# A change to a kernel

A Trainium2 kernel in Tile for eight cores. Each change is traced through the code before it is run; then its result is given, and at the end why.

## The inputs

From the reference program:

~~~python
kernel_name = 'mk_conv_attn_hybrid_d2_conv_nhwc256_r2_bd814d'
~~~

The reference program's inputs, by name, type and shape, before any split over the cores:

~~~text
x: bfloat16 [4, 32, 32, 128]
L0_conv_Wq: bfloat16 [128, 128]
L0_conv_Wk: bfloat16 [128, 128]
L0_conv_Wv: bfloat16 [128, 128]
L0_conv_w_lr: bfloat16 [128]
L0_conv_w_forget: bfloat16 [128]
L0_conv_w_eta: bfloat16 [128]
L0_conv_w1_0: bfloat16 [128, 256]
L0_conv_w2_0: bfloat16 [256, 128]
L0_conv_w1_1: bfloat16 [128, 256]
L0_conv_w2_1: bfloat16 [256, 128]
L1_attn_Wt: bfloat16 [128, 32]
L1_attn_Wx: bfloat16 [128, 32]
L1_attn_bh: bfloat16 [32]
L1_attn_Wa: bfloat16 [32, 1]
L1_attn_ba: bfloat16 [1]
L1_ffn_Wr: bfloat16 [128, 8]
L1_ffn_br: bfloat16 [8]
L1_ffn_ln_g: bfloat16 [8, 128]
L1_ffn_ln_b: bfloat16 [8, 128]
L1_ffn_W1: bfloat16 [8, 128, 512]
L1_ffn_b1: bfloat16 [8, 512]
L1_ffn_W2: bfloat16 [8, 512, 128]
L1_ffn_b2: bfloat16 [8, 128]
~~~

## The kernel

This version passes the check below. Parts that the changes do not touch are left out, as marked.

~~~python
import math
import ml_dtypes
import numpy as np
import concourse.bass as bass
from concourse import mybir
AF = mybir.ActivationFunctionType
ALU = mybir.AluOpType
AX = mybir.AxisListType
BF = mybir.dt.bfloat16
F32 = mybir.dt.float32
PSUM = bass.MemoryType.PSUM
GC1 = math.sqrt(2.0 / math.pi)
GA = 0.044715
NT = 32
# ... lines 15 to 17 left out
def _consts():
# ... lines 19 to 30 left out
    band = ((p[:, None] <= s[None, :]) & (s[None, :] <= p[:, None] + 31)).astype(np.float32)
# ... lines 32 to 41 left out
def kernel(tc, ins, outs):
    nc = tc.nc
    pe, ve, ac, gp, sp = nc.tensor, nc.vector, nc.scalar, nc.gpsimd, nc.sync
    half = nc.partition_id() % 2
    half_ve = half
# ... lines 47 to 53 stand in the diff
        n = in_.shape[0]
        if e not in ph_:
            ph_[e] = cst.tile([128, 8], F32, name="pw%d" % len(ph_))
            gp.memset(ph_[e][:], e)
        if pre is not None:
            ve.tensor_scalar(out, in_, pre[0], None, pre[1])
            in_ = out
        gp.tensor_tensor(out, in_, ph_[e][0:n, 0 : in_.shape[1]], ALU.pow)
    def mm(out, lhsT, rhs, start, stop, skip=False):
        return pe.matmul(out, lhsT, rhs, start=start, stop=stop, skip_group_check=skip)
    with tc.tile_pool(name="cst", bufs=1) as cst:
        eyef = cst.tile([128, 128], F32, name="eyef")
        eyeb = cst.tile([128, 128], BF, name="eyeb")
        band = cst.tile([128, 160], BF, name="band")
# ... lines 68 to 74 stand in the diff
        wq = cst.tile([128, 128], BF, name="wq")
        wv = cst.tile([128, 128], BF, name="wv")
        w10 = cst.tile([128, 256], BF, name="w10")
        a_w = cst.tile([128, 2, 128], BF, name="a_w")
# ... lines 79 to 81 left out
        dum = cst.tile([1, 4], F32, name="dum")
        ve.memset(dum[:], 0.0)
        ac.activation(dum[0:1, 0:1], dum[0:1, 1:2], AF.Gelu_apprx_tanh)
        sp.dma_start(out=xall[:, 0:4, :], in_=xv[:, 0:4, :])
        ac.dma_start(out=xall[:, 4:8, :], in_=xv[:, 4:8, :])
        gp.dma_start(out=eyeb[:], in_=cb_d[:, 0:128])
        sp.dma_start(out=g4[:], in_=cf_d[:, 0:128])
        ac.dma_start(out=wkx[:, 0:128], in_=ins["L0_conv_Wk"][:, :])
        for i, n in enumerate(("L0_conv_w_lr", "L0_conv_w_forget", "L0_conv_w_eta")):
            (sp, ac, gp)[i].dma_start(out=wkx[:, 128 + i : 129 + i], in_=ins[n].rearrange("(a b) -> a b", b=1))
        sp.dma_start(out=lg[:].rearrange("p a b -> p (a b)"), in_=cf_d[:, 128:640])
        ac.dma_start(out=wv[:], in_=ins["L0_conv_Wv"][:, :])
        sp.dma_start(out=ind[:].rearrange("p a b -> p (a b)"), in_=cf_d[:, 640:896])
        sp.dma_start(out=w10[:], in_=ins["L0_conv_w1_0"][:, :])
        sp.dma_start(out=a_w[:], in_=ins["L0_conv_w2_0"].rearrange("(c p) d -> p c d", p=128))
# ... lines 97 to 103 stand in the diff
        bh4 = cst.tile([128, 1], BF, name="bh4")
        wabd = cst.tile([128, 4], BF, name="wabd")
        w1 = cst.tile([128, 8, 512], BF, name="w1")
        w2 = cst.tile([128, 8, 4, 128], BF, name="w2")
        wr_b = cst.tile([128, 8], BF, name="wr_b")
        br_b = cst.tile([1, 8], BF, name="br_b")
        lngb = cst.tile([8, 2, 128], BF, name="lngb")
        b1r = cst.tile([32, 128], BF, name="b1r")
        b2r = cst.tile([8, 128], BF, name="b2r")
        onesr = cst.tile([1, 128], BF, name="onesr")
        gp.memset(wabd[:], 0.0)
        gp.memset(onesr[:], 1.0)
        loads = []
        ld = lambda o, i: loads.append((o, i))
        ld(xwin[:, 1:4, :], xf[bass.ds(half * 512 + 112, 384), :].rearrange("(g p) c -> p g c", p=128))
        ld(xwin[0:16, 0, :], xf[bass.ds(half * 496, 16), :])
        ld(xwin[16:128, 0, :], xf[bass.ds(half * 512, 112), :])
        ld(xwin[0:16, 4, :], xf[bass.ds(half * 512 + 496, 16), :])
        ld(xwin[16:32, 4, :], xf[bass.ds(half * 496 + 512, 16), :])
        ld(wq[:], ins["L0_conv_Wq"][:, :])
        ld(lngb[:, 0, :], ins["L1_ffn_ln_g"][:, :])
        ld(lngb[:, 1, :], ins["L1_ffn_ln_b"][:, :])
        ld(b1r[:], ins["L1_ffn_b1"].rearrange("e (c p) -> (e c) p", p=128))
# ... lines 127 to 134 stand in the diff
            ld(wabd[32 * g : 32 * g + 32, g : g + 1], ins["L1_attn_Wa"][:, :])
        ld(wr_b[:], ins["L1_ffn_Wr"][:, :])
        ld(br_b[:], ins["L1_ffn_br"].rearrange("(a b) -> a b", a=1))
        ld(b2r[:], ins["L1_ffn_b2"][:, :])
        for o, i in loads[0:6]:
            sp.dma_start(out=o, in_=i)
        del loads[0:6]
        for e in range(8):
            ld(w1[:, e, :], ins["L1_ffn_W1"][e, :, :])
            ld(w2[:, e, :, :], ins["L1_ffn_W2"][e, :, :].rearrange("(c p) d -> p c d", p=128))
# ... lines 145 to 149 left out
        gnsb = cst.tile([128, 2], F32, name="gnsb")
        coef = lambda n, w=32: cst.tile([128, w], F32, name=n)
        sT, omf, eta, bt, b2, rb, rb2, soe, ooe = (coef(n) for n in ("sT", "omf", "eta", "bt", "b2", "rb", "rb2", "soe", "ooe"))
        al, bpre = coef("al", 33), coef("bpre", 33)
        kbT = cst.tile([128, 1024], BF, name="kbT")
# ... lines 155 to 161 stand in the diff
        bT = cst.tile([128, 8], BF, name="bT")
        ks31 = cst.tile([64, 128], BF, name="ks31")
        qtok = cst.tile([128, 5, 128], BF, name="qtok")
        v32 = lambda t: t[:].rearrange("p (t i) -> p t i", i=32)
        bc = lambda c, a, n: c[:, a : a + n, None].to_broadcast([128, n, 32])
        with tc.tile_pool(name="su", bufs=1) as su, tc.tile_pool(name="sups", bufs=1, space=PSUM) as sups:
            st = su.tile([128, 2, 6], F32, name="st")
            pxt = []
            for h in range(2):
                p = sups.tile([128, 512], BF, name="pxt%d" % h)
                for j in range(4):
                    pe.transpose(p[:, 128 * j : 128 * j + 128], xall[:, 4 * h + j, :], eyeb[:])
                ve.bn_stats(st[:, h, :], p[:])
                pxt.append(p)
            mv = su.tile([128, 2], F32, name="mv")
# ... lines 177 to 281 left out
            wn = [128, 128, 128, 128, 32]
# ... lines 283 to 305 left out
        ET = mybir.EngineType
        with (
            tc.tile_pool(name="sc", bufs=1) as sc,
            tc.tile_pool(name="scps", bufs=1, space=PSUM) as scps,
            tc.manual_schedule(engines={ET.PE, ET.Activation, ET.DVE, ET.Pool}),
        ):
            gc = sc.tile([128, 8, 1024], BF, name="gc")
            hist = sc.tile([128, 8, 256], BF, name="hist")
            def tk(shape):
                return scps.tile(shape, F32, name="tk", tag="tk", bufs=3)
            def glp_piece(b):
# ... lines 317 to 322 left out
                def fin():
                    for c in range(2):
                        rw = slice(32 * c, 32 * c + 32)
# ... lines 326 to 350 left out
            A, B, D = a_w[:], b_w[:], d_w[:]
# ... lines 352 to 363 left out
            def pa_prefetch(pa, t):
# ... lines 365 to 369 left out
                for j in range(nh):
                    rows = 32 * ((t - 2) % 4 + 1) if j == nh - 1 else 128
# ... lines 372 to 375 left out
            def st_(shape, name, dt=BF, bufs=2):
                return sc.tile(shape, dt, name=name, tag=name, bufs=bufs)
# ... lines 378 to 388 left out
            U = {"A": flat(A), "B": B, "D": flat(D)}
            us = sc.tile([128, 256], F32, name="us", tag="us", bufs=2)
            ve.tensor_scalar(us[:], U["D"], ooe[:, 0:1], None, ALU.mult)
            vD = None
            for t in range(NT):
                tok = slice(32 * t, 32 * t + 32)
                last = t == NT - 1
                rs_ = (t + 1) % 8 == 0
# ... lines 397 to 402 left out
                p1 = scps.tile([128, 32], F32, name="ph", tag="ph", bufs=1)
# ... lines 404 to 406 left out
                h1 = st_([128, 32], "h1")
# ... lines 408 to 416 left out
                if last:
# ... lines 418 to 421 left out
                    fpre = sc.tile([128, 256], F32, name="fpre")
# ... lines 423 to 434 left out
                g1 = st_([128, 64], "g1")
# ... lines 436 to 441 left out
                p2 = scps.tile([128, 32], F32, name="ph", tag="ph", bufs=1)
# ... lines 443 to 475 left out
                p3 = scps.tile([128, 32], F32, name="ph", tag="ph", bufs=1)
# ... lines 477 to 503 left out
                td = tk([32, 128])
                mm(td[:], dh1[:], eyeb[:], True, True)
                dh1t = st_([32, 128], "dh1t")
                ac.activation(dh1t[:], td[:], AF.Copy)
                da0 = st_([64, 128], "da0", BF, 4)
                ve.tensor_tensor(da0[:], pd0[:], d0t[:], ALU.mult)
                for o, i in loads[2 * t : 2 * t + 2] if t < NT - 1 else loads[2 * t :]:
                    sp.dma_start(out=o, in_=i)
                for c in range(0 if last else 2):
                    sp.dma_start(
                        out=hist[32 * (t % 4) : 32 * (t % 4) + 32, t // 4, 128 * c : 128 * c + 128],
# ... lines 515 to 526 stand in the diff
                    mm(pgd[:, 128 * c : 128 * c + 128], gdh[:, 128 * c : 128 * c + 128], gdh[:, 256:384], True, True)
                for f in pre[len(pre) - late :] if late else []:
                    f()
# ... lines 530 to 552 stand in the diff
                tail = {}
                if not last:
                    if vD is None:
                        nvD = vds
                    else:
                        nvD = st_([128, 256], "vD", F32)
                        gp.tensor_tensor(nvD[:], vD[:], vds[:], ALU.add)
                    if rs_:
                        sc_ = st_([128, 256], "vD", F32)
                        gp.tensor_scalar(sc_[:], nvD[:], bpre[:, t + 1 : t + 2], 0.0, ALU.mult, ALU.add)
                        nvD = sc_
                    vD = nvD
                    us = st_([128, 256], "us", F32)
                    gp.tensor_scalar(us[:], new["D"][:], ooe[:, t + 1 : t + 2], 0.0, ALU.mult, ALU.add)
                    gp.tensor_tensor(us[:], us[:], vD[:], ALU.add)
                    for f in pool_extra[0:1]:
                        f()
                    del pool_extra[0:1]
                    if t == 10:
# ... lines 572 to 577 stand in the diff
                            mm(p[:, 256 * i + 128 * c : 256 * i + 128 * c + 128], new[n][:, 128 * c : 128 * c + 128], eyeb[:], True, True)
                    DT = st_([128, 256], "DT")
                    def Dtr(hold=hold, tr=tr):
                        hold["D"] = tk([128, 256])
                        tr(hold["D"], "D", 0)
                    def DTc(DT=DT, hold=hold, t=t, rs_=rs_):
                        if rs_:
                            ac.activation(DT[:], hold["D"][:], AF.Copy)
                        else:
                            ac.activation(DT[:], hold["D"][:], AF.Copy, scale=b2[:, t + 1 : t + 2])
# ... lines 588 to 590 left out
                    def Btr(tr=tr, hold=hold):
                        tr(hold["p"], "B", 1)
                    ABn = st_([128, 2, 256], "ABT")
                    def ABTc(ABn=ABn, hold=hold):
                        ac.activation(ABn[:].rearrange("p a b -> p (a b)"), hold["p"][:], AF.Copy)
# ... lines 596 to 599 left out
                        npiece += 1
                    pa = npa
                U = new
# ... lines 603 to 668 stand in the diff
                    mm(p[:], W[:, 128 * c : 128 * c + 128], src[:, a:b], True, True)
                    ac.activation(g[:, c, a:b], p[:], AF.Gelu_apprx_tanh)
            return g
# ... lines 672 to 745 stand in the diff
        def hadd(eng, r0, n):
            dst = sub_ap(H, r0 * (R + 1), [[R + 1, n], [32, 5], [1, 32]])
# ... lines 748 to 899 stand in the diff
~~~

## The check

Each version is built for the chip and then run in the instruction-level simulator with its race detector on. The run must end, and the outputs must be finite and agree with the reference within bounds. A version can fail by a data race, a semaphore race, a deadlock, NaN or inf, wrong values, a read of memory that it has not written, or a refusal by the build. The simulator fills memory that was never written with NaN and refuses most reads of bytes that still belong to an earlier tile. Tile gives a tile its slot at its first write; tiles of one tag take their slots in the order in which the code first writes them, while other ready work may be reordered; a deadlock over slots is found when the kernel is built.

## Change 1, to the kernel above

~~~diff
--- before.py
+++ after.py
@@ -47,7 +47,11 @@
     cf_np, cb_np, mk_np = _consts()
     cf_d = nc.inline_tensor(cf_np, "constf")
     cb_d = nc.inline_tensor(cb_np, "constb")
-    mk_d = nc.inline_tensor(mk_np, "constm")
+    mk_d = nc.inline_tensor(mk_np.astype(ml_dtypes.bfloat16), "constm")
+    hm_np = np.zeros((64, 2), np.float32)
+    hm_np[0:32, 0] = 1.0
+    hm_np[32:64, 1] = 1.0
+    hm_d = nc.inline_tensor(hm_np, "consth")
     xf = ins["x"].rearrange("b h w c -> (b h w) c")
     ph_ = {}
     def powr(out, in_, pre, e):
@@ -68,7 +72,7 @@
         g4 = cst.tile([128, 128], F32, name="g4")
         lg = cst.tile([128, 4, 128], F32, name="lg")
         ind = cst.tile([128, 8, 32], F32, name="ind")
-        maskt = cst.tile([128, 32, 4], F32, name="maskt")
+        maskt = cst.tile([128, 32, 4], BF, name="maskt")
         xall = cst.tile([128, 8, 128], BF, name="xall")
         xv = xf.rearrange("(j p) c -> p j c", p=128)
         wkx = cst.tile([128, 131], BF, name="wkx")
@@ -97,7 +101,8 @@
         sp.dma_start(out=b_w[:], in_=ins["L0_conv_w1_1"][:, :])
         sp.dma_start(out=d_w[:], in_=ins["L0_conv_w2_1"].rearrange("(c p) d -> p c d", p=128))
         gp.memset(glp[:], 0.0)
-        xown = cst.tile([128, 4, 128], BF, name="xown")
+        xown = cst.tile([128, 2, 2, 128], BF, name="xown")
+        xnat = cst.tile([128, 4, 128], BF, name="xnat")
         xwin = cst.tile([128, 5, 128], BF, name="xwin")
         wt4 = cst.tile([128, 32], BF, name="wt4")
         wx4 = cst.tile([128, 32], BF, name="wx4")
@@ -127,8 +132,12 @@
         ld(eyef[:], cf_d[:, 896:1024])
         ld(band[:], cb_d[:, 128:288])
         ld(maskt[:].rearrange("p a b -> p (a b)"), mk_d[bass.ds(half, 1), :, :].rearrange("a p f -> (a p) f"))
-        ld(xown[:], xf[bass.ds(half * 512, 512), :].rearrange("(p g) c -> p g c", g=4))
+        ld(xnat[:], xf[bass.ds(half * 512, 512), :].rearrange("(g p) c -> p g c", p=128))
+        for h in range(2):
+            ld(xown[:, h, :, :], xf[bass.ds(half * 512 + 256 * h, 256), :].rearrange("(p g) c -> p g c", g=2))
         ld(wt4[:], ins["L1_attn_Wt"][:, :])
+        hm = cst.tile([64, 1], F32, name="hm")
+        ld(hm[:], hm_d[:, bass.ds(half, 1)])
         ld(wx4[:], ins["L1_attn_Wx"][:, :])
         for g in range(4):
             ld(bh4[32 * g : 32 * g + 32, :], ins["L1_attn_bh"].rearrange("(a b) -> a b", b=1))
@@ -155,7 +164,7 @@
         kvbT = cst.tile([128, 1024], BF, name="kvbT")
         cc_ = cst.tile([128, 8, 32], F32, name="cc")
         c2 = cst.tile([128, 8, 32], F32, name="c2")
-        fw = cst.tile([128, 4, 256], BF, name="fw")
+        mine = [cst.tile([128, 2, 128], BF, name="mine%d" % i) for i in range(2)]
         fws = cst.tile([128, 4, 256], BF, name="fws")
         w1g = cst.tile([128, 8, 512], BF, name="w1g")
         gT = cst.tile([128, 8], F32, name="gT")
@@ -515,12 +524,16 @@
                         in_=da0[32 * c : 32 * c + 32, :],
                     )
                 new = {n: st_([128, 256], "w" + n) for n in "ABD"}
+                hc = bass.ds(half * 128, 128)
                 def upd(v, name):
                     w = new[name]
+                    if last:
+                        i = "0ABD".index(name)
+                        ve.scalar_tensor_tensor(w[:, 0:128], U[name][:, hc], ooe[:, t : t + 1], v[:, hc], ALU.mult, ALU.add)
+                        ve.tensor_scalar(mine[i // 2][:, i % 2, :], w[:, 0:128], bpre[:, 32:33], None, ALU.mult)
+                        return
                     ve.scalar_tensor_tensor(w[:], U[name], ooe[:, t : t + 1], v, ALU.mult, ALU.add)
-                    if last:
-                        ve.tensor_scalar(fw[:, 1 + "AB".index(name), :], w[:], bpre[:, 32:33], None, ALU.mult)
-                    elif rs_:
+                    if rs_:
                         ve.tensor_scalar(w[:], w[:], bpre[:, t + 1 : t + 2], None, ALU.mult)
                 pgd = tk([128, 256])
                 for c in range(2):
@@ -530,23 +543,24 @@
                 for c in range(2):
                     mm(vA[:, 128 * c : 128 * c + 128], g0t[:, 128 * c : 128 * c + 128], dh1t[:], t == 0 and c == 0, False, True)
                 upd(vA, "A")
-                vds = st_([128, 256], "vds", F32)
-                ac.activation(vds[:], pgd[:], AF.Copy)
-                gp.tensor_tensor(new["D"][:], us[:], vds[:], ALU.add)
-                if last:
-                    gp.tensor_scalar(fw[:, 3, :], new["D"][:], bpre[:, 32:33], 0.0, ALU.mult, ALU.add)
-                elif rs_:
+                if not last:
+                    vds = st_([128, 256], "vds", F32)
+                    ac.activation(vds[:], pgd[:], AF.Copy)
+                    gp.tensor_tensor(new["D"][:], us[:], vds[:], ALU.add)
+                if rs_ and not last:
                     gp.tensor_scalar(new["D"][:], new["D"][:], bpre[:, t + 1 : t + 2], 0.0, ALU.mult, ALU.add)
                 if last:
-                    for c in range(2):
-                        pfl = tk([128, 128])
-                        mm(pfl[:], ks31[32 * c : 32 * c + 32, :], da0[32 * c : 32 * c + 32, :], True, True)
-                        cs = slice(128 * c, 128 * c + 128)
-                        ve.tensor_tensor(fw[:, 0, cs], fpre[:, cs], pfl[:], ALU.add)
+                    pfl = tk([128, 128])
+                    mm(pfl[:], ks31[:], da0[:], True, True)
+                    ve.tensor_tensor(mine[0][:, 0, :], fpre[:, hc], pfl[:], ALU.add)
                 if not last:
                     mm(npa[:], da0[:], glp[:, t + 1].rearrange("p a b -> p (a b)"), False, True, True)
                 mm(vB, gdh[:, 384:512], hd[:], t == 0, False, True)
                 upd(vB, "B")
+                if last:
+                    wD = new["D"]
+                    ve.tensor_tensor(wD[:, 0:128], us[:, hc], pgd[:, hc], ALU.add)
+                    ve.tensor_scalar(mine[1][:, 1, :], wD[:, 0:128], bpre[:, 32:33], None, ALU.mult)
                 if rs_ and not last:
                     for v in (vA, vB):
                         ac.activation(v, v, AF.Copy, scale=bpre[:, t + 1 : t + 2])
@@ -572,6 +586,8 @@
                         gp.tensor_tensor(ks[:], ktok[:], cc_[:, :, 31:32].to_broadcast([128, 8, 128]), ALU.mult)
                         for c in range(2):
                             sp.dma_start(out=ks31[32 * c : 32 * c + 32, :], in_=ks[96:128, 7, :])
+                    if t == 14:
+                        gp.tensor_scalar(ks31[:], ks31[:], hm[:, 0:1], 0.0, ALU.mult, ALU.add)
                     hold = {}
                     def tr(p, n, i, new=new):
                         for c in range(2):
@@ -603,66 +619,94 @@
         rest(tc, nc, locals())
 def rest(tc, nc, L):
     pe, ve, ac, gp, sp = nc.tensor, nc.vector, nc.scalar, nc.gpsimd, nc.sync
+    ET = mybir.EngineType
     powr = L["powr"]
     mm, ins, outs, cst = L["mm"], L["ins"], L["outs"], L["cst"]
-    eyeb, eyef, fw, fws, gnsb = L["eyeb"], L["eyef"], L["fw"], L["fws"], L["gnsb"]
-    xown, xwin, wq = L["xown"], L["xwin"], L["wq"]
+    eyeb, eyef, mine, fws = L["eyeb"], L["eyef"], L["mine"], L["fws"]
+    xown, xnat, xwin = L["xown"], L["xnat"], L["xwin"]
+    w1, w1g, w2, gT, bT, dum = L["w1"], L["w1g"], L["w2"], L["gT"], L["bT"], L["dum"]
     NW = 544
-    with tc.tile_pool(name="r", bufs=1) as r, tc.tile_pool(name="rps", bufs=1, space=PSUM) as rps:
+    wn = [128, 128, 128, 128, 32]
+    f3 = lambda t: t.rearrange("p a b -> p (a b)")
+    with (
+        tc.tile_pool(name="r", bufs=1) as r,
+        tc.tile_pool(name="rps", bufs=1, space=PSUM) as rps,
+        tc.manual_schedule(engines={ET.PE}),
+    ):
         big = lambda shape=(128, 512), dt=F32: rps.tile(list(shape), dt, name="big", tag="big", bufs=4)
-        acc_ = lambda shape=(128, 512), dt=F32: rps.tile(list(shape), dt, name="acc_", tag="acc_", bufs=4)
-        f3 = lambda t: t.rearrange("p a b -> p (a b)")
-        mine = r.tile([128, 512], BF, name="mine")
-        every = r.tile([128, 8, 512], BF, name="every")
-        ve.tensor_copy(mine[:], f3(fw[:])[:, bass.ds(L["half_ve"] * 512, 512)])
-        wn = [128, 128, 128, 128, 32]
-        qtok = L["qtok"]
-        lngb, b1r, w1, w1g, gT, bT = L["lngb"], L["b1r"], L["w1"], L["w1g"], L["gT"], L["bT"]
+        acc_ = lambda shape=(128, 512), dt=F32: rps.tile(list(shape), dt, name="acc_", tag="acc_", bufs=3)
+        one = lambda shape=(128, 512), dt=F32: rps.tile(list(shape), dt, name="one", tag="one", bufs=1)
+        sb = lambda shape, name, dt=F32: r.tile(shape, dt, name=name)
+        every = [sb([128, 8, 2, 128], "every%d" % i, BF) for i in range(2)]
+        with tc.collective(replica_groups=[list(range(8))], shared_outs=[every[0][:], every[1][:]], sems=2) as col:
+            for i in range(2):
+                col.remote_dma_broadcast_einops(
+                    every[i][:].rearrange("p r a b -> p r (a b)"),
+                    f3(mine[i][:]),
+                    remote_sem=col.sems[i],
+                    repeat="R p f -> S p R f",
+                )
+            for i in range(2):
+                col.wait_inc(col.sems[i], 16, acquire=[every[i][:]])
         pgb = big([128, 2, 8], BF)
         for i in range(2):
-            pe.transpose(pgb[:, i, :], lngb[:, i, :], eyeb[0:8, 0:8])
+            pe.transpose(pgb[:, i, :], L["lngb"][:, i, :], eyeb[0:8, 0:8])
         ve.tensor_copy(gT[:], pgb[:, 0, :])
         ve.tensor_copy(bT[:], pgb[:, 1, :])
-        pb1 = big([128, 32], BF)
-        pe.transpose(pb1[:], b1r[:], eyeb[0:32, 0:32])
-        b1s = r.tile([128, 32], F32, name="b1s")
-        ve.tensor_copy(b1s[:], pb1[:])
         pqT = big([128, 1024], BF)
         for w in range(5):
             n = wn[w]
-            pe.transpose(pqT[:, 128 * w : 128 * w + n], qtok[0:n, w, :], eyeb[0:n, 0:n])
-        qT = r.tile([128, NW], BF, name="qT")
+            pe.transpose(pqT[:, 128 * w : 128 * w + n], L["qtok"][0:n, w, :], eyeb[0:n, 0:n])
+        qT = sb([128, NW], "qT", BF)
         ac.activation(qT[:], pqT[:, 0:NW], AF.Copy)
+        pb1 = big([128, 32], BF)
+        pe.transpose(pb1[:], L["b1r"][:], eyeb[0:32, 0:32])
+        b1s = sb([128, 32], "b1s")
+        ve.tensor_copy(b1s[:], pb1[:])
+        pbr = big([128, 8])
+        mm(pbr[:], L["onesr"][:], L["br_b"][:], True, True)
+        brs = sb([128, 8], "brs")
+        ve.tensor_copy(brs[:], pbr[:])
+        qeye = sb([128, 128], "qeye", BF)
+        ve.tensor_scalar(qeye[:], eyeb[:], 0.25, None, ALU.mult)
+        pXa = one([128, 2, 128])
+        pXb = acc_([128, 3, 128])
+        pN = [acc_([128, 2, 128]) for _ in range(2)]
+        pX = [pXa[:, 0, :], pXa[:, 1, :], pXb[:, 0, :], pXb[:, 1, :], pXb[0:32, 2, :]]
+        for w in range(5):
+            n = wn[w]
+            mm(pX[w], eyeb[0:n, 0:n], xwin[0:n, w, :], w in (0, 2), False, True)
+        for g in range(4):
+            mm(pN[g // 2][:, g % 2, :], eyeb[:], xnat[:, g, :], g % 2 == 0, False, True)
+        pbb = big([128, 32])
+        for e in range(8):
+            for c in range(4):
+                mm(pbb[:, 4 * e + c : 4 * e + c + 1], w1[:, e, 128 * c : 128 * c + 128], bT[:, e : e + 1], True, True)
+        b1f = sb([128, 32], "b1f")
+        ve.tensor_tensor(b1f[:], pbb[:], b1s[:], ALU.add)
         for e in range(8):
             ve.tensor_scalar(w1g[:, e, :], w1[:, e, :], gT[:, e : e + 1], None, ALU.mult)
-        wrf = r.tile([128, 8], F32, name="wrf")
+        wrf = sb([128, 8], "wrf")
         gp.tensor_copy(wrf[:], L["wr_b"][:])
-        pbr = big([128, 8])
-        mm(pbr[:], L["onesr"][:], L["br_b"][:], True, True)
-        brs = r.tile([128, 8], F32, name="brs")
-        ve.tensor_copy(brs[:], pbr[:])
-        qp = r.tile([128, 192], BF, name="qp")
+        qp = sb([128, 192], "qp", BF)
         gp.memset(qp[:], 0.0)
-        mv = r.tile([128, 5, 2], F32, name="mv2")
-        ve.memset(mv[:], 1.0)
-        qeye = r.tile([128, 128], BF, name="qeye")
-        ve.tensor_scalar(qeye[:], eyeb[:], 0.25, None, ALU.mult)
-        with tc.collective(replica_groups=[list(range(8))], shared_outs=[every[:]], sems=1) as col:
-            (recv,) = col.sems
-            col.remote_dma_broadcast_einops(every[:], mine[:], remote_sem=recv, repeat="R p f -> S p R f")
-            col.wait_inc(recv, 16, acquire=[every[:]])
+        mv = sb([128, 5, 2], "mv2")
+        gp.memset(mv[:], 1.0)
+        warm = big()
+        for i in range(8):
+            mm(warm[:], eyeb[:], w1[:, i % 8, :], True, True)
         def mean(i, eng):
-            pm = big([128, 256])
+            pm = big([128, 2, 128])
             for b in range(4):
-                mm(pm[:], qeye[:], every[:, 2 * b + i // 2, 256 * (i % 2) : 256 * (i % 2) + 256], b == 0, b == 3)
+                mm(pm[:], qeye[:], every[i // 2][:, 2 * b : 2 * b + 2, i % 2, :], b == 0, b == 3)
             if eng is ac:
-                ac.activation(fws[:, i, :], pm[:], AF.Copy)
+                ac.activation(fws[:, i, :], f3(pm[:]), AF.Copy)
             else:
-                ve.tensor_copy(fws[:, i, :], pm[:])
+                ve.tensor_copy(fws[:, i, :], f3(pm[:]))
             return fws[:, i, :]
         splits = [(0, 272), (272, 544)]
         def mlp_up(W, src, name):
-            g = r.tile([128, 2, NW], BF, name=name)
+            g = sb([128, 2, NW], name, BF)
             for a, b in splits:
                 for c in range(2):
                     p = big([128, 272])
@@ -672,74 +716,74 @@
         W10 = mean(0, ac)
         A = mean(1, ve)
         g0 = mlp_up(W10, qT, "mg0")
-        B = mean(2, ve)
-        h1 = r.tile([128, NW], BF, name="mh1")
+        h1 = sb([128, NW], "mh1", BF)
+        ph = []
         for a, b in splits:
             p = big([128, 272])
             mm(p[:], eyeb[:], qT[:, a:b], True, False)
+            ph.append(p)
+        B = mean(2, ve)
+        for (a, b), p in zip(splits, ph):
             for c in range(2):
                 mm(p[:], A[:, 128 * c : 128 * c + 128], g0[:, c, a:b], False, c == 1)
             ve.tensor_copy(h1[:, a:b], p[:])
         D = mean(3, ve)
         g1 = mlp_up(B, h1, "mg1")
-        dum = L["dum"]
         ac.activation(dum[0:1, 0:1], g1[0:1, 1, NW - 1 : NW], AF.Exp)
-        pX = acc_([128, 4, 128])
-        pX4 = acc_([32, 128])
-        pO = [acc_([128, 2, 128]) for _ in range(2)]
-        def tok_sum(dst, a, n, lhs_x, x_in, first, close):
-            mm(dst, lhs_x, x_in, first, False, True)
-            mm(dst, h1[:, a], eyeb[:], False, False, True)
+        wcol = [slice(128 * w, 128 * w + wn[w]) for w in range(5)]
+        ncol = [slice(16 + 128 * g, 144 + 128 * g) for g in range(4)]
+        for w in range(5):
+            mm(pX[w], h1[:, wcol[w]], eyeb[:], False, False, True)
+        for g in range(4):
+            mm(pN[g // 2][:, g % 2, :], h1[:, ncol[g]], eyeb[:], False, False, True)
+        dcol = lambda c: D[:, 128 * c : 128 * c + 128]
+        for w in range(5):
             for c in range(2):
-                mm(dst, g1[:, c, a], D[:, 128 * c : 128 * c + 128], False, close and c == 1, True)
-        for w in range(5):
-            n = wn[w]
-            dst = pX[:, w, :] if w < 4 else pX4[:]
-            tok_sum(dst, slice(128 * w, 128 * w + n), n, eyeb[0:n, 0:n], xwin[0:n, w, :], w in (0, 4), True)
+                mm(pX[w], g1[:, c, wcol[w]], dcol(c), False, c == 1, True)
         for g in range(4):
-            tok_sum(pO[g // 2][:, g % 2, :], slice(16 + g, 528, 4), 128, eyeb[:], xown[:, g, :], g % 2 == 0, False)
-        xlw = r.tile([128, 5, 128], BF, name="xlw")
-        st = r.tile([128, 5, 6], F32, name="st2")
-        rsd = r.tile([128, 5], F32, name="rsd")
-        nmr = r.tile([128, 5], F32, name="nmr")
-        pxl = big([128, 1024], BF)
-        for w in range(5):
-            n = wn[w]
-            src = pX[:, w, :] if w < 4 else pX4[:]
-            ve.bn_stats(st[0:n, w, :], src)
-        for w in range(5):
-            ve.bn_aggr(mv[0 : wn[w], w, :], st[0 : wn[w], w, :])
-        powr(rsd[:], f3(mv[:, :, 1:2]), (1e-5, ALU.add), -0.5)
-        ve.scalar_tensor_tensor(nmr[:], f3(mv[:, :, 0:1]), -1.0, rsd[:], ALU.mult, ALU.mult)
-        for w in range(5):
-            n = wn[w]
-            src = pX[:, w, :] if w < 4 else pX4[:]
-            if w in (1, 3):
-                ac.activation(xlw[0:n, w, :], src, AF.Identity, bias=nmr[0:n, w : w + 1], scale=rsd[0:n, w : w + 1])
+            for c in range(2):
+                mm(pN[g // 2][:, g % 2, :], g1[:, c, ncol[g]], dcol(c), False, False, True)
+        xlw = sb([128, 5, 128], "xlw", BF)
+        st = sb([128, 5, 6], "st2")
+        rsd = sb([128, 5], "rsd")
+        nmr = sb([128, 5], "nmr")
+        xlT = sb([128, NW], "xlT", BF)
+        for ws in ((0, 1), (2, 3, 4)):
+            for w in ws:
+                ve.bn_stats(st[0 : wn[w], w, :], pX[w])
+            for w in ws:
+                ve.bn_aggr(mv[0 : wn[w], w, :], st[0 : wn[w], w, :])
+            s = slice(ws[0], ws[-1] + 1)
+            powr(rsd[:, s], f3(mv[:, s, 1:2]), (1e-5, ALU.add), -0.5)
+        for ws in ((0, 1), (2, 3, 4)):
+            s = slice(ws[0], ws[-1] + 1)
+            ve.scalar_tensor_tensor(nmr[:, s], f3(mv[:, s, 0:1]), -1.0, rsd[:, s], ALU.mult, ALU.mult)
+            pxl = big([128, 1024], BF)
+            for w in ws:
+                n = wn[w]
+                if w in (1, 3):
+                    ac.activation(xlw[0:n, w, :], pX[w], AF.Identity, bias=nmr[0:n, w : w + 1], scale=rsd[0:n, w : w + 1])
+                else:
+                    ve.tensor_scalar(xlw[0:n, w, :], pX[w], mv[0:n, w, 0:1], rsd[0:n, w : w + 1], ALU.subtract, ALU.mult)
+                pe.transpose(pxl[:, 128 * w : 128 * w + n], xlw[0:n, w, :], eyeb[0:n, 0:n])
+            if ws[0] == 0:
+                ac.activation(xlT[:, 0:256], pxl[:, 0:256], AF.Copy)
             else:
-                ve.tensor_scalar(xlw[0:n, w, :], src, mv[0:n, w, 0:1], rsd[0:n, w : w + 1], ALU.subtract, ALU.mult)
-            pe.transpose(pxl[:, 128 * w : 128 * w + n], xlw[0:n, w, :], eyeb[0:n, 0:n])
-        xlT = r.tile([128, NW], BF, name="xlT")
-        ac.activation(xlT[:, 0:272], pxl[:, 0:272], AF.Copy)
-        ve.tensor_copy(xlT[:, 272:NW], pxl[:, 272:NW])
-        pbb = big([128, 32])
-        for e in range(8):
-            for c in range(4):
-                mm(pbb[:, 4 * e + c : 4 * e + c + 1], w1[:, e, 128 * c : 128 * c + 128], bT[:, e : e + 1], True, True)
-        b1f = r.tile([128, 32], F32, name="b1f")
-        ve.tensor_tensor(b1f[:], pbb[:], b1s[:], ALU.add)
+                ve.tensor_copy(xlT[:, 256:NW], pxl[:, 256:NW])
         pqa = big([128, 128])
         pka = big([128, 160])
         for g in range(4):
             mm(pqa[32 * g : 32 * g + 32, :], L["wt4"][:], xlT[:, 16 + 128 * g : 144 + 128 * g], True, True)
+        for g in range(4):
             mm(pka[32 * g : 32 * g + 32, :], L["wx4"][:], xlT[:, 128 * g : 128 * g + 160], True, True)
-        kk = r.tile([128, 160], BF, name="kk")
+        kk = sb([128, 160], "kk", BF)
         ve.tensor_scalar(qp[:, 31:159], pqa[:], L["bh4"][:, 0:1], None, ALU.add)
         ac.activation(kk[:], pka[:], AF.Copy)
         R = 192
-        H = r.tile([128, 32, R], BF, name="H")
-        T = r.tile([128, 32, 128], BF, name="T")
+        H = sb([128, 32, R], "H", BF)
+        T = sb([128, 32, 128], "T", BF)
         pe_ = big([128, 32, 4])
+        mm(f3(pe_[:]), eyeb[:], f3(L["maskt"][:]), True, False, True)
         def sub_ap(t, off, dims):
             a = t[:]
             return bass.AP(a.tensor, a.offset + off, [list(a.ap[0])] + dims)
@@ -748,152 +792,195 @@
             i0 = sub_ap(qp, r0, [[1, n], [32, 5], [1, 32]])
             i1 = sub_ap(kk, r0, [[1, n], [32, 5], [0, 32]])
             eng.tensor_tensor(dst, i0, i1, ALU.add)
-        with tc.manual_schedule(engines={mybir.EngineType.PE}):
-            for r0, n, eng in ((0, 2, ve), (2, 2, ve), (4, 4, ve), (8, 4, gp), (12, 4, ve), (16, 4, ve), (20, 4, gp), (24, 4, ve), (28, 4, ve)):
+        with tc.manual_schedule(engines={ET.Activation}):
+            for r0, n, eng in ((0, 2, ve), (2, 2, ve), (4, 4, gp), (8, 4, ve), (12, 4, ve), (16, 4, gp), (20, 4, ve), (24, 4, gp), (28, 4, ve)):
                 hadd(eng, r0, n)
                 ac.activation(T[:, r0 : r0 + n, :], H[:, r0 : r0 + n, 31:159], AF.Tanh)
                 for q in range(r0, r0 + n):
-                    mm(pe_[:, q, :], T[:, q, :], L["wabd"][:], True, True)
-            warm = big()
-            for _ in range(10):
-                mm(warm[:, 0:256], eyeb[:], T[:, 30:32, :].rearrange("p a b -> p (a b)"), True, True)
-            em = r.tile([128, 32, 4], F32, name="em")
-            ve.tensor_tensor(f3(em[:]), f3(pe_[:]), f3(L["maskt"][:]), ALU.add)
-            mx = r.tile([128, 4], F32, name="mx")
-            ve.reduce_max(mx[:], em[:].rearrange("p r g -> p g r"), AX.X)
-            ve.tensor_tensor(em[:], em[:], mx[:, None, :].to_broadcast([128, 32, 4]), ALU.subtract)
-            exs = r.tile([128, 32, 4], F32, name="exs")
-            ac.activation(f3(exs[:]), f3(em[:]), AF.Exp)
-            ac.activation(dum[0:1, 1:2], exs[0:1, 0, 0:1], AF.Gelu)
-            sm = r.tile([128, 4], F32, name="sm")
-            ve.reduce_sum(sm[:], exs[:].rearrange("p r g -> p g r"), AX.X)
-            rsm = r.tile([128, 4], F32, name="rsm")
-            ve.reciprocal(rsm[:], sm[:])
-            aw = r.tile([128, 4, 32], BF, name="aw")
-            ve.tensor_tensor(aw[:], exs[:].rearrange("p r g -> p g r"), rsm[:, :, None].to_broadcast([128, 4, 32]), ALU.mult)
-            st3 = r.tile([128, 4, 6], F32, name="st3")
-            mv3 = r.tile([128, 4, 2], F32, name="mv3")
-            bandv = L["band"][:].rearrange("p (a b) -> p a b", b=32)
-            for h in range(2):
-                ad = r.tile([128, 2, 5, 32], BF, name="ad", tag="ad", bufs=2)
-                ve.tensor_tensor(
-                    ad[:],
-                    aw[:, 2 * h : 2 * h + 2, None, :].to_broadcast([128, 2, 5, 32]),
-                    bandv[:, None, :, :].to_broadcast([128, 2, 5, 32]),
-                    ALU.mult,
-                )
-                adf = ad[:].rearrange("p g a b -> p g (a b)")
-                pat = big([128, 2, 128], BF)
-                pat2 = big([32, 2, 128], BF)
-                for g in range(2):
-                    pe.transpose(pat[:, g, :], adf[:, g, 0:128], eyeb[:])
-                    pe.transpose(pat2[:, g, :], adf[:, g, 128:160], eyeb[:])
-                at = r.tile([128, 2, 128], BF, name="at", tag="at", bufs=2)
-                at2 = r.tile([32, 2, 128], BF, name="at2", tag="at2", bufs=2)
-                ac.activation(at[:], pat[:], AF.Copy)
-                ve.tensor_copy(at2[:], pat2[:])
-                for G in range(4):
-                    for g in range(2):
-                        w = 2 * h + g
-                        dst = pO[G // 2][32 * w : 32 * w + 32, G % 2, :]
-                        mm(dst, at[:, g, G::4], xlw[:, w, :], False, False, True)
-                        mm(dst, at2[:, g, G::4], xlw[0:32, w + 1, :], False, True, True)
-            warm = big()
-            for _ in range(12):
-                mm(warm[:, 0:256], eyeb[:], at[:].rearrange("p a b -> p (a b)"), True, True)
-            for G in range(4):
-                ve.bn_stats(st3[:, G, :], pO[G // 2][:, G % 2, :])
-            for G in range(4):
+                    mm(pe_[:, q, :], T[:, q, :], L["wabd"][:], False, q == 31, True)
+        pP = one([128, 4, 128])
+        pcol = [slice(16 + 256 * (i // 2) + i % 2, 16 + 256 * (i // 2) + 256, 2) for i in range(4)]
+        for i in range(4):
+            mm(pP[:, i, :], eyeb[:], xown[:, i // 2, i % 2, :], i == 0, False, True)
+            mm(pP[:, i, :], h1[:, pcol[i]], eyeb[:], False, False, True)
+            for c in range(2):
+                mm(pP[:, i, :], g1[:, c, pcol[i]], dcol(c), False, False, True)
+        mx = sb([128, 4], "mx")
+        ve.reduce_max(mx[:], pe_[:].rearrange("p r g -> p g r"), AX.X)
+        em = sb([128, 32, 4], "em")
+        ve.tensor_tensor(em[:], pe_[:], mx[:, None, :].to_broadcast([128, 32, 4]), ALU.subtract)
+        exs = sb([128, 32, 4], "exs")
+        ac.activation(f3(exs[:]), f3(em[:]), AF.Exp)
+        ac.activation(dum[0:1, 1:2], exs[0:1, 0, 0:1], AF.Gelu)
+        sm = sb([128, 4], "sm")
+        ve.reduce_sum(sm[:], exs[:].rearrange("p r g -> p g r"), AX.X)
+        rsm = sb([128, 4], "rsm")
+        ve.reciprocal(rsm[:], sm[:])
+        bandv = L["band"][:].rearrange("p (a b) -> p a b", b=32)
+        ats = []
+        for g in range(4):
+            ad = sb([128, 5, 32], "ad%d" % g, BF)
+            ve.scalar_tensor_tensor(
+                ad[:], exs[:, None, :, g].to_broadcast([128, 5, 32]), rsm[:, g : g + 1], bandv, ALU.mult, ALU.mult
+            )
+            pat = big([128, 128], BF)
+            pat2 = big([32, 128], BF)
+            pe.transpose(pat[:], f3(ad[:])[:, 0:128], eyeb[:])
+            pe.transpose(pat2[:], f3(ad[:])[:, 128:160], eyeb[:])
+            at = sb([128, 128], "at%d" % g, BF)
+            at2 = sb([32, 128], "at2%d" % g, BF)
+            ac.activation(at[:], pat[:], AF.Copy)
+            ve.tensor_copy(at2[:], pat2[:])
+            ats.append((at, at2))
+            if g:
+                attend(mm, pN, ats, xlw, g - 1)
+        attend(mm, pN, ats, xlw, 3)
+        st3 = sb([128, 4, 6], "st3")
+        mv3 = sb([128, 4, 2], "mv3")
+        r12 = sb([128, 4], "r12")
+        r1 = sb([128, 4], "r1")
+        t12 = sb([128, 4], "t12")
+        ir2 = sb([128, 4], "ir2")
+        nm3 = sb([128, 4], "nm3")
+        for h in range(2):
+            s = slice(2 * h, 2 * h + 2)
+            for G in (2 * h, 2 * h + 1):
+                ve.bn_stats(st3[:, G, :], pN[h][:, G % 2, :])
+            for G in (2 * h, 2 * h + 1):
                 ve.bn_aggr(mv3[:, G, :], st3[:, G, :])
-            var = f3(mv3[:, :, 1:2])
-            r12 = r.tile([128, 4], F32, name="r12")
-            r1 = r.tile([128, 4], F32, name="r1")
-            t12 = r.tile([128, 4], F32, name="t12")
-            ir2 = r.tile([128, 4], F32, name="ir2")
-            ve.tensor_scalar(t12[:], var, 1.0 + 1e-5, 1e-10, ALU.mult, ALU.add)
-            powr(r12[:], t12[:], None, -0.5)
-            powr(r1[:], var, (1e-5, ALU.add), -0.5)
-            ve.tensor_tensor(ir2[:], t12[:], r12[:], ALU.mult)
-            xn = r.tile([128, 4, 128], F32, name="xn")
-            x3 = r.tile([128, 4, 128], F32, name="x3")
-            xnTb = r.tile([128, 512], BF, name="xnTb")
-            xnTf = r.tile([128, 512], F32, name="xnTf")
-            for h in range(2):
-                pxn = big([128, 256])
-                for g in range(2):
-                    G = 2 * h + g
-                    ve.tensor_scalar(xn[:, G, :], pO[h][:, g, :], mv3[:, G, 0:1], r12[:, G : G + 1], ALU.subtract, ALU.mult)
-                    pe.transpose(pxn[:, 128 * g : 128 * g + 128], xn[:, G, :], eyef[:])
-                ac.activation(xnTb[:, 256 * h : 256 * h + 256], pxn[:], AF.Copy)
-                ve.tensor_copy(xnTf[:, 256 * h : 256 * h + 256], pxn[:])
-            for h in range(2):
-                ve.tensor_copy(x3[:, 2 * h : 2 * h + 2, :], pO[h][:])
-            ve.tensor_tensor(ir2[:], ir2[:], r1[:], ALU.mult)
-            w2 = L["w2"]
-            acc = x3
-            omine = [r.tile([128, 2, 128], BF, name="omine%d" % i) for i in range(2)]
-            we = r.tile([128, 4, 8], F32, name="we")
-            def up(e, c):
-                p = big([128, 512])
-                mm(p[:], w1g[:, e, 128 * c : 128 * c + 128], xnTb[:], True, True)
-                h = r.tile([128, 512], BF, name="h", tag="h", bufs=8)
-                ac.activation(h[:], p[:], AF.Gelu, bias=b1f[:, 4 * e + c : 4 * e + c + 1])
-                return h
-            with tc.manual_schedule(engines={mybir.EngineType.Activation}):
-                hs = [up(0, c) for c in range(4)]
-                plg = acc_([128, 4, 8])
-                for g in range(4):
-                    mm(plg[:, g, :], xnTf[:, 128 * g : 128 * g + 128], wrf[:], True, True)
-                lo = r.tile([128, 4, 8], F32, name="lo")
-                ve.tensor_tensor(lo[:], plg[:], ir2[:, :, None].to_broadcast([128, 4, 8]), ALU.mult)
-                ve.tensor_tensor(lo[:], lo[:], brs[:, None, :].to_broadcast([128, 4, 8]), ALU.add)
-                m8 = r.tile([128, 4, 8], F32, name="m8")
-                for g in range(4):
-                    ve.max(m8[:, g, :], lo[:, g, :])
-                mid = r.tile([128, 4], F32, name="mid")
-                ve.tensor_tensor(mid[:], f3(m8[:, :, 0:1]), f3(m8[:, :, 1:2]), ALU.add)
-                u = r.tile([128, 4, 8], F32, name="u")
-                ve.scalar_tensor_tensor(u[:], mid[:, :, None].to_broadcast([128, 4, 8]), -0.5, lo[:], ALU.mult, ALU.add)
-                sel = r.tile([128, 4, 8], F32, name="sel")
-                ve.tensor_tensor(sel[:], lo[:], m8[:, :, 1:2].to_broadcast([128, 4, 8]), ALU.is_ge)
-                weT = r.tile([8, 512], BF, name="weT")
+            ve.tensor_scalar(t12[:, s], f3(mv3[:, s, 1:2]), 1.0 + 1e-5, 1e-10, ALU.mult, ALU.add)
+            powr(r12[:, s], t12[:, s], None, -0.5)
+        for w in range(4):
+            for g in range(2):
+                dst = pP[64 * (w % 2) : 64 * (w % 2) + 64, 2 * (w // 2) + g, :]
+                mm(dst, ats[w][0][:, g::2], xlw[:, w, :], False, False, True)
+                mm(dst, ats[w][1][:, g::2], xlw[0:32, w + 1, :], False, False, True)
+        xn = sb([128, 4, 128], "xn")
+        xnTb = sb([128, 512], "xnTb", BF)
+        xnTf = sb([128, 512], "xnTf")
+        for h in range(2):
+            s = slice(2 * h, 2 * h + 2)
+            pxn = big([128, 256])
+            ve.scalar_tensor_tensor(nm3[:, s], f3(mv3[:, s, 0:1]), -1.0, r12[:, s], ALU.mult, ALU.mult)
+            for g in range(2):
+                G = 2 * h + g
+                if g == 1:
+                    ac.activation(xn[:, G, :], pN[h][:, g, :], AF.Identity, bias=nm3[:, G : G + 1], scale=r12[:, G : G + 1])
+                else:
+                    ve.tensor_scalar(xn[:, G, :], pN[h][:, g, :], mv3[:, G, 0:1], r12[:, G : G + 1], ALU.subtract, ALU.mult)
+                pe.transpose(pxn[:, 128 * g : 128 * g + 128], xn[:, G, :], eyef[:])
+            ac.activation(xnTb[:, 256 * h : 256 * h + 256], pxn[:], AF.Copy)
+            ve.tensor_copy(xnTf[:, 256 * h : 256 * h + 256], pxn[:])
+        powr(r1[:], f3(mv3[:, :, 1:2]), (1e-5, ALU.add), -0.5)
+        ve.tensor_tensor(ir2[:], t12[:], r12[:], ALU.mult)
+        ve.tensor_tensor(ir2[:], ir2[:], r1[:], ALU.mult)
+        omine = [sb([128, 2, 128], "omine%d" % i, BF) for i in range(2)]
+        allo = [sb([128, 8, 256], "allo%d" % i, BF) for i in range(2)]
+        of = outs[0].rearrange("b h w c -> (b h w c)").rearrange("(r h p f) -> h p r f", r=8, h=2, p=128)
+        weP = sb([128, 4, 8], "weP")
+        parts = [(0, 384), (384, 512)]
+        rows = [[slice(0, 128), slice(0, 128), slice(0, 64), slice(0, 64)], [None, None, slice(64, 128), slice(64, 128)]]
+        def up(k, e, c):
+            a, b = parts[k]
+            p = big([128, 512])
+            mm(p[:, 0 : b - a], w1g[:, e, 128 * c : 128 * c + 128], xnTb[:, a:b], True, True)
+            h = r.tile([128, b - a], BF, name="h", tag="h%d" % k, bufs=8)
+            ac.activation(h[:], p[:, 0 : b - a], AF.Gelu, bias=b1f[:, 4 * e + c : 4 * e + c + 1])
+            return h
+        def down(k, e, c, h, po):
+            first = c == 0
+            for i in range(4):
+                rw = rows[k][i]
+                if rw is None:
+                    continue
+                cols = slice(256 * (i // 2) + i % 2, 256 * (i // 2) + 256, 2) if k == 0 and i < 2 else slice(i % 2 + (256 if k == 0 else 0), None, 2)
+                mm(po[rw, i, :], h[:, cols], w2[:, e, c, :], first and i == (0, 2)[k], c == 3, True)
+        with tc.manual_schedule(engines={ET.Activation}):
+            hs = [up(0, 0, c) for c in range(4)]
+            plg = acc_([128, 4, 8])
+            for g in range(4):
+                mm(plg[:, g, :], xnTf[:, 128 * g : 128 * g + 128], wrf[:], True, True)
+            lo = sb([128, 4, 8], "lo")
+            ve.tensor_tensor(lo[:], plg[:], ir2[:, :, None].to_broadcast([128, 4, 8]), ALU.mult)
+            ve.tensor_tensor(lo[:], lo[:], brs[:, None, :].to_broadcast([128, 4, 8]), ALU.add)
+            m8 = sb([128, 4, 8], "m8")
+            for g in range(4):
+                ve.max(m8[:, g, :], lo[:, g, :])
+            mid = sb([128, 4], "mid")
+            ve.tensor_tensor(mid[:], f3(m8[:, :, 0:1]), f3(m8[:, :, 1:2]), ALU.add)
+            u = sb([128, 4, 8], "u")
+            ve.scalar_tensor_tensor(u[:], mid[:, :, None].to_broadcast([128, 4, 8]), -0.5, lo[:], ALU.mult, ALU.add)
+            sel = sb([128, 4, 8], "sel")
+            ve.tensor_tensor(sel[:], lo[:], m8[:, :, 1:2].to_broadcast([128, 4, 8]), ALU.is_ge)
+            we = sb([128, 4, 8], "we")
+            weTf = sb([8, 512], "weTf")
+            weT = sb([8, 512], "weT", BF)
+            acc = None
+            accB = None
+            for k in range(2):
                 for e in range(8):
                     nhs = []
                     po = acc_([128, 4, 128])
                     for c in range(4):
                         if e < 7:
-                            nhs.append(up(e + 1, c))
-                        if e == 0 and c == 1:
+                            nhs.append(up(k, e + 1, c))
+                        elif k == 0:
+                            nhs.append(up(1, 0, c))
+                        if k == 0 and e == 0 and c == 3:
                             ac.activation(f3(u[:]), f3(u[:]), AF.Tanh)
                             ve.tensor_scalar(u[:], u[:], 0.5, 0.5, ALU.mult, ALU.add)
                             ve.tensor_tensor(we[:], u[:], sel[:], ALU.mult)
-                        for g in range(4):
-                            mm(po[:, g, :], hs[c][:, 128 * g : 128 * g + 128], w2[:, e, c, :], c == 0 and g == 0, c == 3, True)
-                    if e == 1:
-                        pwt = acc_([8, 512])
-                        for g in range(4):
-                            mm(pwt[:, 128 * g : 128 * g + 128], we[:, g, :], eyef[:], True, True)
-                        ve.tensor_copy(weT[:], pwt[:])
-                    if e == 2:
-                        pb2 = acc_([128, 4, 128])
-                        for g in range(4):
-                            mm(pb2[:, g, :], weT[:, 128 * g : 128 * g + 128], L["b2r"][:], True, True)
+                        down(k, e, c, hs[c], po)
+                        if k == 0 and e == 1 and c == 1:
+                            pwt = big([8, 512])
+                            for g in range(4):
+                                mm(pwt[:, 128 * g : 128 * g + 128], we[:, g, :], eyef[:], True, True)
+                            ve.tensor_copy(weTf[:], pwt[:])
+                            ve.tensor_copy(weT[:], weTf[:])
+                        if k == 0 and e == 1 and c == 3:
+                            pwp = big([128, 4, 8])
+                            for i in range(4):
+                                cols = slice(256 * (i // 2) + i % 2, 256 * (i // 2) + 256, 2)
+                                mm(pwp[:, i, :], weTf[:, cols], eyef[0:8, 0:8], True, True)
+                            ve.tensor_copy(weP[:], pwp[:])
+                    if k == 0 and e == 2:
+                        for i in range(4):
+                            cols = slice(256 * (i // 2) + i % 2, 256 * (i // 2) + 256, 2)
+                            mm(pP[:, i, :], weT[:, cols], L["b2r"][:], False, True, True)
                         na = r.tile([128, 4, 128], F32, name="acc", tag="acc", bufs=2)
-                        ve.tensor_tensor(na[:], pb2[:], acc[:], ALU.add)
+                        ve.tensor_tensor(na[:, 0:2, :], pP[:, 0:2, :], acc[:, 0:2, :], ALU.add)
+                        ve.tensor_tensor(na[0:64, 2:4, :], pP[0:64, 2:4, :], acc[0:64, 2:4, :], ALU.add)
+                        accB = sb([128, 4, 128], "accB")
+                        ve.tensor_copy(accB[64:128, 2:4, :], pP[64:128, 2:4, :])
                         acc = na
                     nacc = r.tile([128, 4, 128], F32, name="acc", tag="acc", bufs=2)
-                    for g in range(4):
-                        dst = omine[g // 2][:, g % 2, :] if e == 7 else nacc[:, g, :]
-                        ve.scalar_tensor_tensor(dst, po[:, g, :], we[:, g, e : e + 1], acc[:, g, :], ALU.mult, ALU.add)
+                    for i in range(4):
+                        rw = rows[k][i]
+                        if rw is None:
+                            continue
+                        dst = omine[i // 2][rw, i % 2, :] if e == 7 else nacc[rw, i, :]
+                        if acc is None:
+                            ve.tensor_scalar(dst, po[rw, i, :], weP[rw, i, e : e + 1], None, ALU.mult)
+                        else:
+                            ve.scalar_tensor_tensor(dst, po[rw, i, :], weP[rw, i, e : e + 1], acc[rw, i, :], ALU.mult, ALU.add)
                     acc = nacc
                     hs = nhs
-        allo = [r.tile([128, 8, 256], BF, name="allo%d" % i) for i in range(2)]
-        of = outs[0].rearrange("b h w c -> (b h w c)").rearrange("(r p f) -> p r f", r=8, p=128)
-        with tc.collective(replica_groups=[list(range(8))], shared_outs=[allo[0][:], allo[1][:]], sems=2) as col:
-            for i in range(2):
-                col.remote_dma_broadcast_einops(allo[i][:], f3(omine[i][:]), remote_sem=col.sems[i], repeat="R p f -> S p R f")
-            for i in range(2):
-                col.wait_inc(col.sems[i], 16, acquire=[allo[i][:]])
-        for i in range(2):
-            for k, eng in ((0, sp), (1, ac)):
-                eng.dma_start(out=of[:, 4 * k : 4 * k + 4, 256 * i : 256 * i + 256], in_=allo[i][:, 4 * k : 4 * k + 4, :])
+                acc = accB
+                spans = [[(0, slice(0, 128)), (1, slice(0, 64))], [(1, slice(64, 128))]][k]
+                touched = [allo[i][rw, :, :] for i, rw in spans]
+                with tc.collective(replica_groups=[list(range(8))], shared_outs=touched, sems=1) as col:
+                    for i, rw in spans:
+                        col.remote_dma_broadcast_einops(
+                            allo[i][rw, :, :], f3(omine[i][rw, :, :]), remote_sem=col.sems[0], repeat="R p f -> S p R f"
+                        )
+                    col.wait_inc(col.sems[0], 16 * len(spans), acquire=touched)
+                for i, rw in spans:
+                    if k == 0:
+                        sp.dma_start(out=of[i, rw, :, :], in_=allo[i][rw, :, :])
+                    else:
+                        for j in range(2):
+                            sp.dma_start(out=of[i, rw, 4 * j : 4 * j + 4, :], in_=allo[i][rw, 4 * j : 4 * j + 4, :])
+def attend(mm, pN, ats, xlw, w):
+    dst = pN[w // 2][:, w % 2, :]
+    mm(dst, ats[w][0][:], xlw[:, w, :], False, False, True)
+    mm(dst, ats[w][1][:], xlw[0:32, w + 1, :], False, True, True)
~~~

### Trace

1. Hunks in order.
 - Constants: `mk_d` becomes bf16; a new `hm_d` of shape [64,2] is added.
 - `maskt` becomes BF.
 - `xown` is reshaped to [128,2,2,128]; `xnat` [128,4,128] is new.
 - Loads: `xnat`, two `xown` halves and `hm` are added to the `loads` list.
 - `fw` is replaced by two `mine` tiles [128,2,128].
 - Last trip (t=31): only one half of A, B, D and the first weight is formed, through `hc`.
 - t=14: `ks31` is scaled by `hm`.
 - `rest`: PE is on a manual schedule. Tags are `big` (4), `acc_` (3) and `one` (1), 8 PSUM banks in all. Two broadcasts fill `every[i]`.
 - Token sums are split into `pX` (5 windows), `pN` (natural order) and `pP` (output order).
 - The mask is added by PE into `pe_`; attention uses `exs` and `rsm` directly.
 - FFN: two parts (384 and 128 tokens), tags `h0`/`h1`, new `weTf`, `weP`, `accB`, and one output collective per part.

2. Is `hm` loaded before t=14 reads it? After the first six loads are removed, the list begins lngb, lngb, b1r, eyef, band, maskt, xnat, xown, xown, wt4, hm, so `hm` has index 10. `loads[2 * t : 2 * t + 2]` issues it at t=5. The multiply at t=14 is traced after that and after the t=10 DMA into `ks31`. Each partition keeps 1.0 in rows 0–31 or in rows 32–63 by `half`, so `mm(pfl[:], ks31[:], da0[:], True, True)` with K=64 sums only the wanted half. That agrees with `fpre[:, hc]`.

3. Are the `mine` bytes all written? `"0ABD".index` gives A→1, B→2, D→3. A writes `mine[0][:, 1, :]`, B writes `mine[1][:, 0, :]`, the `wD` lines write `mine[1][:, 1, :]`, and the `pfl` add writes `mine[0][:, 0, :]`. All four slots are filled. `mean(i)` reads `every[i // 2][:, 2 * b : 2 * b + 2, i % 2, :]`: ranks 2b and 2b+1, with even and odd ranks holding columns 0–127 and 128–255. That order matches `half`. On the last trip `vds` is unused, and its only other printed readers sit under `if not last`.

4. PSUM flags. `pXa` holds windows 0 and 1, and only w=0 starts. `pXb` holds windows 2, 3 and 4, and only w=2 starts. The Trainium skill's PSUM page states that `first_mm` clears the whole bank over the written quadrants; w=2 covers all 128 rows, so windows 3 and 4 find clear bits and overwrite on first touch. `pN` starts at g=0 and g=2, once per bank. `pe_` starts once with the 128-column mask matmul and then accumulates 32 four-column products. `pP` starts at i=0, and all four slices are first touched over 128 rows. Nothing is cleared twice.

5. Tag `one`: `pXa` first, then `pP`. The `pP` writes come on PE after the tanh products, and these depend on `xlw`, `xlT` and so on the readers of `pXa`. The slot is released by work that is already behind in PE order, so no cycle forms here.

6. Tag `acc_`, three banks: `pXb`, `pN[0]`, `pN[1]`. `plg` needs one of them; `pXb`'s last reader is the `xlw` step. The e=0 and e=1 `po` tiles then need the `pN` banks, whose last readers are the `xn` lines before the FFN. At e=2, `po` needs `plg`'s bank, read by the `lo` product. The e=3 `po` needs the e=0 `po` to have been read by its scaling line, so that line's own inputs matter; step 8 takes them.

7. FFN columns. Part 0, i<2: `slice(i, 256, 2)` gives 128 tokens. i=2 and 3: `slice(256 + i%2, None, 2)` of a 384-wide `h` gives 64. Part 1 gives 64 of 128, into rows 64–127. Starts are at i=0 for part 0 and i=2 for part 1, once per bank on the quadrants used. `h0` has 8 slots: four current plus four next, and the ninth `up` follows `down(0, 0, 0, ...)` on PE. The shapes agree.

8. Gating weights: who writes `weP` before its first read? The tile is made by `weP = sb([128, 4, 8], "weP")` with no fill. The only printed write is `ve.tensor_copy(weP[:], pwp[:])`, under `if k == 0 and e == 1 and c == 3`.
 By hand, k=0, e=0: c=0..3 run `up(0, 1, c)` and `down(0, 0, c, ...)`. At c=3 `we` is computed, which is a different tile. Neither `e == 1` block is entered. After the c loop, with `acc` None, `ve.tensor_scalar(dst, po[rw, i, :], weP[rw, i, e : e + 1], None, ALU.mult)` runs for i=0..3, reading `weP[0:128, 0:2, 0:1]` and `weP[0:64, 2:4, 0:1]`.
 Then e=1: c=1 makes `pwt`, `weTf` and `weT`; c=3 makes `pwp` and only then copies `weP`. So the code's order is four reads of `weP` at e=0, then the write at e=1.

9. Could the scheduler move the write ahead? Tile records dependencies in the order in which the code makes accesses, so the e=0 reads followed by the e=1 copy are a write-after-read: the copy is held until after those reads. Reordering of ready DVE work therefore cannot supply the value. The removed code used `we[:, g, e : e + 1]`, written within e=0; the replacement has no such write. `weP` is also a tile whose first access is a read, before any write could give it a slot.

10. Is there an earlier trouble? The attention part: `attend(..., g - 1)` runs only after `ats` has that entry, and `xlw[0:32, w + 1, :]` covers w+1=4 with 32 rows, which are written. `mv` is filled with 1.0 before partial rows are read. `accB` is written at e=2 of k=0 on rows 64–127 and read only there at k=1. Output: part 0 sends `omine[0]` whole and rows 0–63 of `omine[1]`, part 1 the rest; the waits are 32 and 16. These agree with one increment of 16 per broadcast, as the first collective uses them.

11. Weighing: the read of `weP` at k=0, e=0 precedes its only write on every schedule. Nothing printed before it stands out as a fault. The forecast is a read of memory that was never written. NaN in the output would only be the consequence, and a refusal at the build over the slotless tile is the lesser alternative.

Verdict before the run: it reads memory that it has not written, or goes out of bounds (chance of passing: 3 in 100).

### Result

The version read memory that it had not written, or went out of bounds.

~~~text
concourse.bass_interp.WorkerFailure: Worker process crashed during simulation: 1 (exit code 1), 2 (exit code 1), 3 (exit code 1), 4 (exit code 1), 5 (exit code 1), 6 (exit code 1), 7 (exit code 1), 8 (exit code 1)
Worker 1 raised RuntimeError: Attempt to read data for sbuf tensor weP_5272 (id: 1192) accessed memory that's uninitialized
(The other workers' errors are in this exception's `raised`, and on stderr.)
~~~

## Trying a fix

Step 8 found this: the message's `weP_5272` is the tile `weP`, uninitialized at the four `k=0, e=0` scaling reads. Both blocks that lead to its copy belong in `e == 0`, `c == 3`, after `we` and before those reads.

~~~diff
--- before.py
+++ after.py
@@ -932,5 +932,5 @@
                             ve.tensor_tensor(we[:], u[:], sel[:], ALU.mult)
                         down(k, e, c, hs[c], po)
-                        if k == 0 and e == 1 and c == 1:
+                        if k == 0 and e == 0 and c == 3:
                             pwt = big([8, 512])
                             for g in range(4):
@@ -938,5 +938,5 @@
                             ve.tensor_copy(weTf[:], pwt[:])
                             ve.tensor_copy(weT[:], weTf[:])
-                        if k == 0 and e == 1 and c == 3:
+                        if k == 0 and e == 0 and c == 3:
                             pwp = big([128, 4, 8])
                             for i in range(4):
~~~

In `e == 0`, `c == 3` the code now forms `we`, `weTf`, `weT` and `weP`, then scales `po`. All of `weP` is written before its first read. The `big` slots that `pwt` and `pwp` take are freed by Gelu reads that wait for nothing later on PE, so no slot cycle is expected. What remains is a fault the crash hid, in the second part's sums or the two output collectives; their rows and counts agree by hand. Chance of passing: 86 in 100.

The patched version passed the check.

The run confirms that `weP` is now written before the first scaling and that no hidden fault stops the check; the patched version was not run on a chip. The patch cures the fault. In PE order the `pwt` and `pwp` products now stand directly behind expert 0's `down` products. In change 1 the `pwt` products followed `down(0, 1, 1, ...)` and the `pwp` products followed `down(0, 1, 3, ...)`. The `e=0` scaling could instead have been held until after the copy.

## Why change 1 failed

The deciding rule is the check's: a DVE read of SBUF that was never written is refused. The order comes from the code. The former kernel scaled by `we[:, g, e : e + 1]`, computed within e=0 at c=1, before the accumulation; that protected it.

A chip would be harmed too, by the code alone: expert 0's product for part 0 would be scaled by whatever bytes lay there instead of the gate weights (not run).

The trace in hindsight. Step 8 decided it, by running e=0 by hand; step 9 rightly held the copy behind the reads.

Step 10 is false in "one increment of 16 per broadcast": each of the eight senders adds 2 to the receiver's semaphore, 16 in all. The waits of 32 and 16 still fit two broadcasts and one. Step 2's "Each partition keeps 1.0" should say each core: `half` picks one column of `hm_d` for the whole core, and the rows are the partitions; its conclusion stands.

Step 11's alternative of a build refusal is settled: the kernel built and stopped in simulation. Step 10's other closures stand in lines that the patched version keeps, and its pass is consistent with them.

To carry over. When a per-item weight is replaced by a rearranged copy that is produced inside the same loop, run the first trip by hand and check that the copy is written before that trip's own use of it, not a trip later.
